# A change to a kernel

A Trainium2 kernel in raw Bass. Each change is traced through the code before it is run; then its result is given, and at the end why.

## The inputs

From the reference program:

~~~python
kernel_name = 'mk_recurrent_d2_jaxref_r8_6fe09d'
~~~

The reference program's inputs, by name, type and shape:

~~~text
L0_attn_x: float32 [2, 512, 256]
L0_attn_norm_scale: float32 [256]
L0_attn_in_proj_w: float32 [256, 1284]
L0_attn_conv_weight: float32 [4, 512]
L0_attn_conv_bias: float32 [512]
L0_attn_A_log: float32 [4]
L0_attn_dt_bias: float32 [4]
L0_attn_D: float32 [512]
L0_attn_out_proj_w: float32 [512, 256]
L0_ffn_gate_w: float32 [8, 256]
L0_ffn_fc1_w: float32 [8, 704, 256]
L0_ffn_fc2_w: float32 [8, 704, 256]
L0_ffn_proj_w: float32 [8, 256, 704]
L1_attn_Wq: float32 [2048, 256]
L1_attn_Wk: float32 [512, 256]
L1_attn_Wv: float32 [512, 256]
L1_attn_Wo: float32 [256, 2048]
L1_ffn_gamma: float32 [256]
L1_ffn_beta: float32 [256]
L1_ffn_weight: float32 [256, 256]
L1_ffn_bias: float32 [256]
L1_ffn_alpha: float32 [256]
~~~

## The kernel

This version passes the check below. Parts that the changes do not touch are left out, as marked.

~~~python
import concourse.bass as bass
from concourse import mybir
from contextlib import ExitStack
F32 = mybir.dt.float32
F32R = mybir.dt.float32r
BF16 = mybir.dt.bfloat16
U32 = mybir.dt.uint32
I32 = mybir.dt.int32
P = 128
BATCH, SEQ, C = 2, 512, 256
T = BATCH * SEQ
NT = T // P
TB = SEQ // P
KC = C // P
HALF = SEQ
# ... lines 16 to 27 left out
H, KVH, HD = 32, 8, 64
GQ = H // KVH
# ... lines 30 to 42 left out
NJ = 2 * T // P + E - 1
# ... lines 44 to 55 left out
TURNED = [[(0, 0, 0)], [(0, 1, 0), (0, 3, 3 * P)], [(1, 0, 0)], [(1, 1, 0), (1, 3, 3 * P)], [(0, 2, 0), (1, 2, 2 * P)]]
STEPS = 5 * PAIRS
# ... lines 58 to 64 stand in the diff
            own += [(n, 2, "S", r, k), (n, 4, "E", r, k), (n + LAG, 3, "T", r, k), (n + LAG + TO_V, 5, "A", r, k)]
        for h in range(2):
            own += [(5 * r + HEADS_AT[h], 5, "N", r, h)]
        own += [(5 * r + 4 + LAG + TO_V + 1, 1, "O", r, 0)]
    for b in range(BATCH):
        if kind != "first":
            own += [(10 * b + 2, 8, "Vh", b, 0), (10 * b + 3, 8, "Vl", b, 0)]
        for m in range(KC):
            own += [(10 * b + 9 + LAG + TO_V + 3 + m, 8.5, "W", b * KC + m, 0)]
    def half(i, n, slow):
        z = [(n, 8, "Q", i, 0), (n + 1, 8, "Q", i, 1), (n + 1, 8, "r", i, 0), (n + 2, 8, "r", i, 1), (n + 3, 6, "a", i, 0),
             (n + 4, 6, "a", i, 1), (n + 5, 8, "h", i, 0)]
# ... lines 77 to 88 stand in the diff
        ready += [(0, 1, "VQ", 0, 0)] + half(2, 3, 0) + half(3, 13, 0)
    ends = [(4 + 2 * n, 8.6, "Z", n, 0) for n in range(KC * BATCH)]
    lists = {"first": [(own, False), (ready, False)], "middle": [(own, True), (own, False), (ready, False)],
             "last": [(own, True), (own, False)], "tail": [(own, True), (ends, False)]}[kind]
    picked = [(n - late * STEPS, p, late, op, i, k) for at, late in lists for n, p, op, i, k in at if (n >= STEPS) == late]
    return [z[2:] for z in sorted(picked, key=lambda z: z[:2])]
def side_by_side():
    z = []
    for j in range(NJ + 1):
        at = 4 * j
# ... lines 99 to 105 left out
        if j > 0:
            z += [(at + 3.1, "PE", "P", j - 1), (at + 3.2, "DVE", "P", j - 1)]
        if 0 < j <= NJ - PICKED:
            z += [(at + 3.3, "POOL", "P", j - 1)]
    z += [(-2, "PE", "X", 0), (-1.9, "ACT", "X", 0)]
# ... lines 111 to 118 stand in the diff
        a = CHUNK_AT[c]
        z += [(a - 4, "POOL", "D", c), (a + 0.5, "PE", "F", c), (a + 1, "ACT", "F", c), (a + 1.5, "PE", "C", c), (a + 2, "ACT", "C", c),
              (a + 2.5, "DVE", "C", c), (a + 3, "POOL", "C", c), (a + 5.5, "PE", "Y", c), (a + 6.5, "DVE", "Y", c), (a + 7.4, "ACT", "O", c),
              (a + 8.4, "DVE", "L", c)]
# ... lines 123 to 130 left out
K_MOVES = 4 * 16
MIXED_IN = (6, 7, 5, 3)
def layered_kernel(nc, x, params, consts, select, rope, w_in, w_out, w_moe, w_moe_tail, w_qkv, w_o, w_sign, out):
# ... lines 134 to 137 left out
    with ctx:
# ... lines 139 to 142 left out
        bank = [ctx.enter_context(nc.psum_tensor(f"bank{i}", [P, HALF], F32)) for i in range(8)]
        cst = sb("cst", [P, NCONST])
        ident, upto, after = cst[:, 0:P], cst[:, P:2 * P], cst[:, 2 * P:3 * P]
        expert_no = cst[:, 3 * P:3 * P + E]
        ones = sb("ones", [P, P])
        par = sb("par", [P, NPARAM])
        x_tok = sb("x_tok", [P, NT, C])
        xnT = sb("xnT", [P, KC, T])
        sT = sb("sT", [P, KC, T])
        stats = sb("stats", [P, NT, 6])
        mv = sb("mv", [P, NT, 2])
        sv = sb("sv", [P, 10, NT])
        id_b = sb("id_b", [P, 4 * P], BF16)
        mask_b = sb("mask_b", [P, P], BF16)
        turns = sb("turns", [P, 3, SEQ])
        wsT = sb("wsT", [P, KC, C], BF16)
# ... lines 159 to 166 left out
        class Map:
            def __init__(self, at):
                self.at = at
            def __call__(self, name, shape, dt=F32):
                t = nc.alloc_sbuf_tensor_at(name, shape, dt, offset=self.at)
                self.at += sized(shape, dt)
                return t
# ... lines 174 to 197 left out
        first = Map(both.at)
# ... lines 199 to 279 left out
        wk0, wv0 = raw("wk0", [P, KC, 2 * P]), raw("wv0", [P, KC, KVH * HD])
        wk0_lo, wv0_lo = lower("wk0_lo", [P, KC, 2 * P], F32R), lower("wv0_lo", [P, KC, KVH * HD], F32R)
        wk0_hi, wv0_hi = upper("wk0_hi", [P, KC, 2 * P], F32R), upper("wv0_hi", [P, KC, KVH * HD], F32R)
        assert raw.at <= kv_at + 3 * KC * HALF * 2 and upper.at <= top_at
        last = Map(top_at - 3 * 2 * KC * KVH * HD * 4)
        q_mix = last("q_mix", [P, 2, 2, HALF])
# ... lines 286 to 288 left out
        attn = Map(low)
        xnT_hi = attn("xnT_hi", [P, KC, T], F32R)
        xnT_lo = attn("xnT_lo", [P, KC, T], F32R)
        prob = attn("prob", [P, 2, 2, NCOL])
        xn1 = attn("xn1", [P, NT, C])
# ... lines 294 to 305 left out
        q_hi = attn("q_hi", [P, 2, HALF], F32R)
        q_lo = attn("q_lo", [P, 2, HALF], F32R)
# ... lines 308 to 310 left out
        v_all = attn("v_all", [P, NT, KVH * HD])
        v_exp = attn("v_exp", [P, NT, HD])
        v_hi = attn("v_hi", [P, NT, 3 * HD], F32R)
        v_lo = attn("v_lo", [P, NT, 3 * HD], F32R)
        nmax = attn("nmax", [P, 2, 2, TB])
# ... lines 316 to 323 stand in the diff
        assert attn.at <= top_at - 3 * 2 * KC * KVH * HD * 4
        xn_rows = nc.dram_tensor("xn_rows", (T, C), F32, kind="Internal").ap()
        y_rows = nc.dram_tensor("y_rows", (2 * T + SLOTS, C), F32, kind="Internal").ap()
        k_rows = nc.dram_tensor("k_rows", (KVH, HD // 2, 2, T), F32, kind="Internal").ap()
        v_rows = nc.dram_tensor("v_rows", (T, KVH * HD), F32, kind="Internal").ap()
# ... lines 329 to 334 left out
        var_ready, root_ready, stat_ready, aggr_ready, xn_ready, h_ready, tr_full, hi_done, lo_done, ones_ready = sems(
            "var_ready root_ready stat_ready aggr_ready xn_ready h_ready tr_full hi_done lo_done ones_ready")
        w_hi_done, w_lo_done, dtb_full, dtb_taken, pr_full, pr_taken = sems(
# ... lines 338 to 342 left out
        y_full, state_full, state_ready, dx_ready, y_ready, y_hi_done, y_lo_done, s_full, s_part = sems(
# ... lines 344 to 356 left out
        sg_ready, back_full, x_ready, q_first, second_ready = sems("sg_ready back_full x_ready q_first second_ready")
        wcen_ready, wsign_ready, sign_ready, sign_full, ab_ready, g1_ready, mask_ready, vpad_ready = sems(
            "wcen_ready wsign_ready sign_ready sign_full ab_ready g1_ready mask_ready vpad_ready")
        k_scaled, turns_full, turns_ready, rp4_ready, wqhi_done, wqlo_done, wohi_done, wolo_done = sems(
            "k_scaled turns_full turns_ready rp4_ready wqhi_done wqlo_done wohi_done wolo_done")
        v_full, v_copied, kx_full, kx_roped, kadd_done, k_in, khi_done, klo_done, vhi_done, vlo_done = sems(
            "v_full v_copied kx_full kx_roped kadd_done k_in khi_done klo_done vhi_done vlo_done")
        qadd_done, qhi_done, qlo_done = sems("qadd_done qhi_done qlo_done")
        x_full = [sem(f"x{k}_full") for k in range(2)]
        x_roped = [sem(f"x{k}_roped") for k in range(2)]
# ... lines 367 to 370 left out
        k_out = [sem(f"k_out{i}") for i in range(3)]
# ... lines 372 to 376 left out
            def then(ins):
                n[0] += 1
                ins.then_inc(signal, 1)
                eng.wait_ge(signal, n[0])
            return then
        vec = nc.vector
        TT, TS, STT = vec.tensor_tensor, vec.tensor_scalar, vec.scalar_tensor_tensor
# ... lines 384 to 389 left out
        def _(sp):
# ... lines 391 to 441 left out
            for c in range(KC):
                for h in range(2):
                    load_wk(0, c, h, wk0[:, c, h * P:(h + 1) * P])
                sp.dma_start(wv0[:, c, :].rearrange("p (g d) -> p g d", d=HD),
                             w_qkv[:, :, c, (GQ + 1) * HD:(GQ + 2) * HD].rearrange("g p d -> p g d")).then_inc(kv_in, 16)
# ... lines 447 to 449 left out
            sp.wait_ge(s_part, TB)
            for n in range(NT // 2):
# ... lines 452 to 460 stand in the diff
                        sp.wait_ge(score_full, g * STEPS + (b * 10 + 10 - STEPS))
                    for i in range(2):
                        for h in range(2 if hh == 0 else 0, GQ):
                            sp.dma_start(qT[(at + i) * 32:(at + i + 1) * 32, b, h, :].bitcast(F32),
                                         src[h * 32:(h + 1) * 32, i, :].bitcast(F32)).then_inc(q_in[b], 16)
            def store_k(r, b):
                to = k_rows.rearrange("(r g) d i t -> r (g d) i t", r=2)[r, :, :, b * HALF:(b + 1) * HALF]
                sp.wait_ge(kadd_done, 4 * r + 2 * b + 2)
# ... lines 469 to 474 stand in the diff
                    src = k_rows[g, :, p % 2, b * HALF:(b + 1) * HALF] if g else k_mix(0, b)[0:32, p % 2, 0, :]
                    sp.dma_start(k_exp[p * 32:(p + 1) * 32, :], src).then_inc(k_in, 16)
            def load_v(g, b):
                sp.wait_ge(vlo_done, g * 2 + (b - 1))
                src = v_rows.rearrange("(t p) (g d) -> g p t d", p=P, d=HD)
                sp.dma_start(v_exp[:, b * TB:(b + 1) * TB, :], src[g, :, b * TB:(b + 1) * TB, :]).then_inc(v_in[b], 16)
            def load_wq(g):
                if g > 0:
                    sp.wait_ge(wqlo_done, g)
                for c in range(KC):
                    src = w_qkv[g, :, c, 0:GQ * HD]
                    for s in range(2):
                        sp.dma_start(wq_raw[:, c, s * P:(s + 1) * P].rearrange("p (h d) -> p h d", h=GQ),
                                     src.rearrange("p (h s d) -> p s h d", s=2, d=HD // 2)[:, s, :, :]).then_inc(wq_in, 16)
# ... lines 489 to 498 left out
            def store_v(b):
                sp.wait_ge(v_copied, (b + 1) * TB)
                sp.dma_start(v_rows.rearrange("(t p) n -> p t n", p=P)[:, b * TB:(b + 1) * TB, :],
                             v_all[:, b * TB:(b + 1) * TB, :]).then_inc(v_out[b], 16)
            sp.wait_ge(kadd_done, 2)
            spread_k(0, 0)
# ... lines 505 to 514 stand in the diff
            sp.wait_ge(k_out[1], 16)
# ... lines 516 to 522 stand in the diff
            spread_k(1, 1)
            load_v(1, 1)
            load_wo(1)
            def group(g, more):
# ... lines 527 to 539 left out
            for b in range(BATCH):
                sp.wait_ge(x_ready, NT // 2 + (b + 1) * TB // 2)
                ts = slice(b * TB, (b + 1) * TB)
# ... lines 543 to 545 left out
        def _(dve):
            then = stepper(dve, vstep)
            def norm_stats(src, ready=None):
                for t in range(NT):
                    if ready:
                        ready(t)
                    vec.bn_stats(stats[:, t, :], src[:, t, :]).then_inc(stat_ready, 1)
                norm_spread()
            def norm_spread():
                dve.wait_ge(stat_ready, NT * norms[0] + NT)
                for t in range(NT):
                    ins = vec.bn_aggr(mv[:, t, :], stats[:, t, :])
                    ins.then_inc(aggr_ready, 1)
                dve.wait_ge(aggr_ready, NT * norms[0] + NT)
# ... lines 560 to 582 stand in the diff
            vec.memset(zeros, 0.0).then_inc(ones_ready, 1)
            then(vec.memset(chosen[:, NT, :], 0.0))
            vec.memset(ptl[0:TAIL, :, :], 0.0).then_inc(pad_zero, 1)
            dve.wait_ge(pool_ready, 5)
            vec.tensor_copy(count_f[:, :], count_i[:, :]).then_inc(counts_ready, 1)
            norm_stats(x_tok, lambda t: dve.wait_ge(x_in[t // TB], 16))
# ... lines 589 to 645 left out
            def place_tokens():
                tiles, first, start, upto_e, step = (per_e[:, i, :] for i in range(5))
# ... lines 648 to 783 left out
            for engine, op, n in side_by_side():
# ... lines 785 to 808 left out
                elif op == "sum":
                    dve.wait_ge(pair_in[n], 32)
                    TT(gy(0, n), gy(0, n), gy(1, n), ALU.add).then_inc(table_ready, 1)
# ... lines 812 to 817 left out
                elif op == "O":
                    residual(n)
# ... lines 820 to 844 stand in the diff
                dve.wait_ge(hi_done, KC * BATCH + k + 1)
                TT(xnT_lo[:, c, cs], bank[k][:, :], xnT_hi[:, c, cs].bitcast(F32), ALU.subtract).then_inc(lo_done, 1)
            def rope_part(mix, x, k):
                TT(mix[:, 0, k, :], x, turns[:, k, :], ALU.mult)
                return TT(mix[:, 1, 1 - k, :], x, turns[:, 2 * (1 - k), :], ALU.mult)
            def rope_k(r, b, k, bk):
                dve.wait_ge(kx_full, 4 * r + 2 * b + k + 1)
                rope_part(k_mix(r, b), bk[:, :], k).then_inc(kx_roped, 1)
            def lower_v(g, b):
                ts = slice(b * TB, (b + 1) * TB)
                dve.wait_ge(vhi_done, g * 2 + (b + 1))
                src = v_all[:, ts, 0:HD] if g == 0 else v_exp[:, ts, :]
                TT(v_lo[:, ts, HD:2 * HD], src, v_hi[:, ts, HD:2 * HD].bitcast(F32), ALU.subtract).then_inc(vlo_done, 1)
# ... lines 858 to 862 left out
            def attend(now, steps):
                for late, op, i, k in steps:
# ... lines 865 to 867 left out
                    if op == "S":
                        bk = bank[(i + k) % 2]
# ... lines 870 to 879 left out
                    elif op == "N":
                        dve.wait_ge(exp_done, q * 5 + (HEADS_AT[k] + 2))
                        vec.reciprocal(rinv[:, i % 2, k, :], rsum[:, i % 2, k, :]).then_inc(rinv_ready, 1)
                    elif op == "T":
                        b_ = (i + k) % 4
                        dve.wait_ge(phi_done, u + 1)
                        TT(p_lo[:, b_, :], bank[2 + b_ % 2][:, :], p_hi[:, b_, :].bitcast(F32), ALU.subtract).then_inc(plo_done, 1)
# ... lines 887 to 892 stand in the diff
                        cs = slice(b * HALF, (b + 1) * HALF)
                        dve.wait_ge(wo_full, g * (BATCH * KC) + (i + 2))
                        if g == 0:
                            vec.tensor_copy(sT[:, m, cs], bank[6 + m][:, :]).then_inc(w_added[m], 1)
                        else:
# ... lines 898 to 933 stand in the diff
                    attend(gp * 2 + (1 + a), schedule("middle"))
            attend(KVH - 1, schedule("last"))
# ... lines 936 to 943 left out
            for n in range(NT // 2):
                dve.wait_ge(back_full, n + 1)
                xt2 = x_tok[:, 2 * n:2 * n + 2, :]
                TT(xt2, xt2, bank[n][:, :].rearrange("p (t c) -> p t c", c=C), ALU.add).then_inc(x_ready, 1)
# ... lines 948 to 956 stand in the diff
            actv(w_in_hi[:, :, :], w_in_sb[:, :, :], ACT.Copy).then_inc(w_hi_done, 1)
            act.wait_ge(par_in, 16)
            act.wait_ge(cst_in, 16)
            for k in range(2 * KC * BATCH):
                b, c = k // KC % BATCH, k % KC
                cs = slice(b * HALF, (b + 1) * HALF)
                act.wait_ge(tr_full, k + 1)
# ... lines 964 to 981 left out
            for n, (b, kind, m) in enumerate(PROJS):
                cs = slice(b * HALF, (b + 1) * HALF)
                bk = bank[2 + n % 6]
# ... lines 985 to 1061 left out
                elif op == "O":
                    upper_y(n)
# ... lines 1064 to 1077 stand in the diff
                    act.wait_ge(x_full[1], g * 2)
                actv(wq_hi[:, :, :], wq_raw[:, :, :], ACT.Copy).then_inc(wqhi_done, 1)
            def copy_v(t):
                act.wait_ge(v_full, t + 1)
                actv(v_all[:, t, :], bank[t // TB * 2 + t % 2][:, :], ACT.Copy).then_inc(v_copied, 1)
            def upper_q(now, i):
                hh = now * 2 + i
                act.wait_ge(qadd_done, hh * 2 + 2)
# ... lines 1086 to 1091 stand in the diff
                if not (isinstance(now, int) and now * STEPS + i * 10 - 10 <= 0):
                    act.wait_ge(score_full, now * STEPS + (i * 10 - 10))
                actv(kT[:, i % 2, 0, :], k_exp[:, :], ACT.Copy).then_inc(khi_done, 1)
            def attend(now, steps):
                for late, op, i, k in steps:
# ... lines 1097 to 1099 left out
                    if op == "E":
                        bk = bank[(i + k) % 2]
# ... lines 1102 to 1109 stand in the diff
                        ins.then_inc(exp_done, 1)
                    elif op == "T":
# ... lines 1112 to 1114 left out
                        actv(p_hi[:, b_, :], bank[2 + b_ % 2][:, :], ACT.Copy).then_inc(phi_done, 1)
# ... lines 1116 to 1127 left out
                    elif op == "KW":
                        act.wait_ge(kv_in, 160)
                        actv(wk_raw[:, :, :], wk_raw[:, :, :], ACT.Copy, scale=HD ** -0.5).then_inc(k_scaled, 1)
                        act.wait_ge(k_scaled, 2)
                        actv(wk_hi[:, :, :], wk_raw[:, :, :], ACT.Copy).then_inc(w_hi_done, 1)
                    elif op == "h":
# ... lines 1134 to 1139 stand in the diff
                        act.wait_ge(av_done, now * STEPS + (10 * i - 6))
                        actv(v_hi[:, ts, HD:2 * HD], v_exp[:, ts, :], ACT.Copy).then_inc(vhi_done, 1)
                    elif op == "F":
                        act.wait_ge(second_ready, 1)
                        actv(xn2[:, i, :], xn1[:, i, :], ACT.Copy, scale=sv[:, 5, i:i + 1]).then_inc(h_ready, 1)
                    elif op == "G":
                        b, c = i // KC, i % KC
                        act.wait_ge(tr_full, 3 * KC * BATCH + i + 1)
                        actv(signT[:, c, b * HALF:(b + 1) * HALF], bank[6 + i % 2][:, :], ACT.Sign, scale=col("gamma", c),
                             bias=col("beta", c)).then_inc(sign_ready, 1)
                    elif op == "Z":
                        m, s = i // 2, i % 2
# ... lines 1152 to 1181 stand in the diff
            for gp in range(KVH // 2 - 1):
                for a in range(2):
# ... lines 1184 to 1187 left out
        def _(gp_):
            GT = pool.tensor_tensor
# ... lines 1190 to 1232 left out
            for engine, op, n in side_by_side():
# ... lines 1234 to 1236 left out
                    first_tap(1, n)
                elif op == "D":
# ... lines 1239 to 1248 stand in the diff
                    gp_.wait_ge(row_taken, n + 1)
                    pool.indirect_dma_start(out=y_rows, out_offset=bass.IndirectOffsetOnAxis(ap=to_row[:, n:n + 1], axis=0),
                                            in_=y_row[:, n % 2, :], in_offset=None).then_inc(row_out[n % 2], 16)
            gp_.wait_ge(row_full, NJ)
            for v in (v_hi, v_lo):
                for z in (0, 2):
                    pool.memset(v[:, :, z * HD:(z + 1) * HD].bitcast(F32), 0.0).then_inc(vpad_ready, 1)
# ... lines 1256 to 1261 left out
            def add_k(r, b, k):
                mix = k_mix(r, b)
                gp_.wait_ge(kx_roped, 4 * r + 2 * b + 2)
                GT(mix[:, k, 0, :], mix[:, k, 0, :], mix[:, k, 1, :], ALU.add).then_inc(kadd_done, 1)
            def attend(now, steps):
                for late, op, i, k in steps:
                    g = now - 1 if late else now
                    q = g * PAIRS + i
                    hh = now * 2 + i
                    if op == "N":
                        gp_.wait_ge(rinv_ready, q * 2 + (k + 1))
# ... lines 1273 to 1276 left out
                    elif op == "VO":
                        gp_.wait_ge(wohi_done, g + 1)
# ... lines 1279 to 1285 stand in the diff
                        gp_.wait_ge(qhi_done, hh + 1)
                        GT(q_lo[:, k, :], q_mix[:, k, 0, :], q_hi[:, k, :].bitcast(F32), ALU.subtract).then_inc(qlo_done, 1)
                    elif op == "Kl":
                        lower_k(hh, i % 2)
                    elif op == "KW":
                        gp_.wait_ge(w_hi_done, 4)
# ... lines 1292 to 1303 stand in the diff
                    attend(gp * 2 + (1 + a), schedule("middle"))
            attend(KVH - 1, schedule("last"))
            attend(KVH, schedule("tail"))
        @block.tensor
        def _(pe):
            def tr(dst, src):
                return nc.tensor.transpose(dst, src, ident)
# ... lines 1311 to 1315 left out
            for k in range(2 * KC * BATCH):
                b, c = k // KC % BATCH, k % KC
                src, ready = (h_tok, h_ready) if k < KC * BATCH else (xn_tok, xn_ready)
# ... lines 1319 to 1354 left out
            for n, (b, kind, m) in enumerate(PROJS):
                cs = slice(b * HALF, (b + 1) * HALF)
                at = {"gate": m * P, "ssm": DI + m * P, "B": B0, "C": C0}[kind]
                bk = bank[2 + n % 6]
# ... lines 1359 to 1383 left out
            def scan_front(c):
                ts = slice(c * P, (c + 1) * P)
# ... lines 1386 to 1481 left out
            def sum_pair(n):
                dst = bank[MIXED_IN[n]]
                pe.wait_ge(table_ready, 4 + PICKED + n + 1)
                mm(dst[:, :], ident, gy(0, n), start=True, stop=False)
                for i in range(PICKED):
                    j = NJ - PICKED + i
                    pe.wait_ge(row_taken, j + 1)
                    for t in range(2):
                        to = dst[:, t * C:(t + 1) * C]
                        mm(to, picks[:, i, 2 * n + t, :], y_low[:, (j - PICKED) % XR, :], start=False, stop=False)
                        ins = mm(to, picks[:, i, 2 * n + t, :], y_up[:, j % 2, :], start=False, stop=i == PICKED - 1 and t == 1)
                ins.then_inc(mixed, 1)
            pe.wait_ge(xend_ready, NT)
# ... lines 1495 to 1519 stand in the diff
                    ins = split3(dst, w_h(c), w_l(c), xnT_hi[:, c, cs], xnT_lo[:, c, cs], c == 0, c == KC - 1)
                return ins
            def make_q(hh, b, k):
                on_rows(bank[6 + k][:, :], lambda c: wq_hi[:, c, k * P:(k + 1) * P], lambda c: wq_lo[:, c, k * P:(k + 1) * P], b).then_inc(x_full[k], 1)
            def make_k(r, b, k, bk):
                w_h, w_l = (wk_hi, wk_lo) if r else (wk0_hi, wk0_lo)
                on_rows(bk[:, :], lambda c: w_h[:, c, k * P:(k + 1) * P], lambda c: w_l[:, c, k * P:(k + 1) * P], b).then_inc(kx_full, 1)
            def make_v(t):
                if t % TB > 1:
                    pe.wait_ge(v_copied, t - 1)
                ts = slice(t * P, (t + 1) * P)
                for c in range(KC):
                    ins = split3(bank[t // TB * 2 + t % 2][:, :], xnT_hi[:, c, ts], xnT_lo[:, c, ts], wv0_hi[:, c, :], wv0_lo[:, c, :],
                                 c == 0, c == KC - 1)
                ins.then_inc(v_full, 1)
            def attend(now, steps, held):
                for late, op, i, k in steps:
# ... lines 1537 to 1543 left out
                    if op == "S":
# ... lines 1545 to 1548 left out
                        if k == 0 and i % 2 == 0:
                            pe.wait_ge(klo_done, now * 2 + (b + 1))
                        pe.wait_ge(exp_done, u + 1)
                        for h, j, at in SCORES[k]:
                            n = (j + 1) * P
                            dst = bank[(i + k) % 2][:, at:at + n]
                            qs = qT[:, b, 2 * (i % 2) + h, j * P:(j + 1) * P]
                            mm(dst, qs, kT[:, b, 0, 0:n], start=(h, j, at) == SCORES[k][0], stop=False)
                            mm(dst, qs, kT[:, b, 1, 0:n], start=False, stop=False)
# ... lines 1558 to 1564 stand in the diff
                        for h, j, at in TURNED[k]:
                            for r in range(j, TB):
                                ins = tr(bank[2 + (i + k) % 2][:, at + (r - j) * P:at + (r - j + 1) * P],
                                         prob[:, i % 2, h, POFF[r] + j * P:POFF[r] + (j + 1) * P])
                        ins.then_inc(pt_full, 1)
                    elif op == "A":
# ... lines 1571 to 1576 stand in the diff
                        for h, j, at in TURNED[k]:
                            n = (TB - j) * P
                            dst = bank[4 + i % 2][:, j * P:j * P + n]
                            vs = slice(HD, 3 * HD) if h == 0 else slice(0, 2 * HD)
                            last = k == 4 and h == 1
# ... lines 1582 to 1584 left out
                    elif op == "W":
# ... lines 1586 to 1591 left out
                                         o_hi[:, b, c, :], o_lo[:, b, c, :], c == 0, c == 1)
                        ins.then_inc(wo_full, 1)
# ... lines 1594 to 1609 stand in the diff
                        if i > 1:
                            pe.wait_ge(g1_ready, i - 1)
                        for c in range(KC):
                            ins = mm(bank[i % 2][:, :], wsT[:, c, m * P:(m + 1) * P], signT[:, c, s * HALF:(s + 1) * HALF],
# ... lines 1614 to 1644 stand in the diff
                for a in range(2):
                    now = gp * 2 + (1 + a)
                    attend(now, schedule("middle"), [(x_roped[k], now * 2 + 2) for k in range(2)])
            attend(KVH - 1, schedule("last"), [(x_roped[k], KVH * 2) for k in range(2)])
            pe.wait_ge(exp_done, KVH * STEPS + 2)
            pe.wait_ge(turns_ready, 2)
            attend(KVH, schedule("tail"), [(w_added[m], (KVH - 1) * BATCH) for m in range(KC)])
            for n in range(NT // 2):
                pe.wait_ge(sg_ready, KC * (n // (TB // 2) + 1))
                for j in range(2 * KC):
                    t, m = 2 * n + j // KC, j % KC
                    ins = tr(bank[n][:, j * P:(j + 1) * P], sT[:, m, t * P:(t + 1) * P])
# ... lines 1657 to 1662 left out
    after = p[:, None] > p[None, :]
# ... lines 1664 to 1698 left out
    cut = FULL * P
# ... lines 1700 to 1719 left out
~~~

## The check

Each version is built for the chip and then run in the instruction-level simulator with its race detector on. The run must end, and the outputs must be finite and agree with the reference within bounds. A version can fail by a data race, a semaphore race, a deadlock, NaN or inf, wrong values, a read of memory that it has not written, or a refusal by the build. The simulator fills memory that was never written with NaN and refuses most reads of bytes that still belong to an earlier tile. The race detector takes semaphore waits and drains, with what follows from them, as order. Queue order serves between TensorE's matmuls and transposes, except in the row-tile case below; on another engine it does not order a compute instruction's write after an earlier compute instruction's read, whatever the distance. It also counts as data races, when nothing orders them, two engines on one PSUM bank and 32-partition quadrant, reads included; two matmuls from different row tiles of one tiling mode into one bank and quadrant; and two Pool instructions in which different Q7 cores both read or both write the same 16 partitions, the cores being counted from each operand's start partition. A wait on an engine's compute instruction covers its earlier compute instructions. Most reads of SBUF or PSUM bytes last written under another tensor's name are refused, padding included.

## Change 1, to the kernel above

~~~diff
--- before.py
+++ after.py
@@ -58,7 +58,8 @@
 LAG = 6
 TO_V = 2
 def schedule(kind):
-    own = [(14, 0, "VO", 0, 0), (1, 8, "Kh", 1, 0), (2, 6, "Kl", 1, 0)]
+    own = [(14, 0, "VO", 0, 0)]
+    own += [(7, 8, "Kh", 1, 0), (8, 6, "Kl", 1, 0)] if kind == "first" else [(1, 8, "Kh", 1, 0), (2, 6, "Kl", 1, 0)]
     for r in range(PAIRS):
         for k in range(5):
             n = 5 * r + k
@@ -77,12 +78,16 @@
         return z + [(n + 6, 6, "l", i, 0), (n + 6 + slow, 6, "l", i, 1)]
     ready = [(11, 8, "Kh", 2, 0), (12, 6, "Kl", 2, 0)]
     if kind == "first":
-        ready += [(0, 7, "KW", 0, 0), (3, 0, "VQ", 0, 0)] + half(1, 0, 1) + half(2, 7, 0) + half(3, 13, 0)
+        ready += [(5, 7, "KW", 0, 0), (3, 0, "VQ", 0, 0)] + half(1, 0, 0) + half(2, 7, 0) + half(3, 13, 0)
+        ready += [(1, 8.9, "R2", 0, 0), (1, 8.6, "V1", 0, 0), (6, 8.6, "V1", 1, 0)]
+        for k in range(2):
+            ready += [(1 + k, 8.1, "K1", 1, k), (2 + k, 8.1, "R1", 1, k), (3 + k, 6.1, "A1", 1, k)]
+        ready += [(2 + t - TB, 8.3, "Vp", t, 0) for t in range(TB, NT)]
         for b in range(BATCH):
-            n = 3 + 7 * b
+            n = 8 + 6 * b
             for k in range(2):
                 ready += [(n + k, 8.2, "Kq", b, k), (n + k + 1, 8.2, "Kr", b, k), (n + k + 4, 6.2, "Ka", b, k)]
-        ready += [(1 + t, 8.95, "F", t, 0) for t in range(NT)]
+        ready += [(3 + t, 8.95, "F", t, 0) for t in range(NT)]
         for k in range(KC * BATCH):
             ready += [(16 + k // 2, 8.4, "G", k, 0)]
     else:
@@ -111,8 +116,8 @@
     for m in range(NCH):
         z += [(7 + 4 * m, "POOL", "tap", m), (8 + 4 * m, "DVE", "taps", m), (10 + 4 * m, "ACT", "xs", m)]
     z += [(-6 + 0.1 * j, "POOL", "X", j) for j in range(XR - 1)]
-    z += [(4 * NJ - 1.4, "ACT", "kv", 0), (4 * NJ - 1.3, "POOL", "kv", 0)]
-    z += [(4 * NJ + 0.1 * n, "DVE", "sum", n) for n in range(NT // 2)]
+    z += [(4 * NJ + 0.5, "ACT", "kv", 0)]
+    z += [(4 * NJ + 4 * (n // BATCH) + 0.1 * n, "DVE", "sum", n) for n in range(NT // 2)]
     z += [(42.6 + 6 * i, "DVE", "pick", i) for i in range(PICKED)]
     z += [(25.6, "DVE", "signs", 0), (33.6, "ACT", "signs", 0), (-1, "ACT", "masks", 0)]
     for c in range(NT):
@@ -316,8 +321,11 @@
         rsum = attn("rsum", [P, 2, 2, TB])
         rinv = attn("rinv", [P, 2, 2, TB])
         o_hi = attn("o_hi", [P, 2, 2, HALF], F32R)
+        k1_mix = Map(attn.at)("k1_mix", [P, 2, 2, HALF])
         o_lo = attn("o_lo", [P, 2, 2, HALF], F32R)
         def k_mix(r, b):
+            if r == 0 and b:
+                return k1_mix[:, :, :, :]
             if r == 0:
                 return prob[:, b, :, :].rearrange("p h n -> p (h n)")[:, 0:4 * HALF].rearrange("p (i j n) -> p i j n", i=2, j=2)
             return v_all[:, b * TB:(b + 1) * TB, :].rearrange("p (i j) n -> p i j n", i=2)
@@ -452,9 +460,9 @@
                 for k in range(2):
                     sp.dma_start(gy(k, n).rearrange("p (t c) -> p t c", c=C), yv[:, k, 2 * n:2 * n + 2, :]).then_inc(pair_in[n], 16)
             sp.wait_ge(s_part, NT)
-            def move_q(g, b):
+            def move_q(g, b, parts=(0, 1)):
                 hh = g * 2 + b
-                for src, done in ((q_hi, qhi_done), (q_lo, qlo_done)):
+                for src, done in [((q_hi, qhi_done), (q_lo, qlo_done))[i] for i in parts]:
                     at = 0 if src is q_hi else 2
                     sp.wait_ge(done, hh + 1 if at == 0 else hh * 2 + 2)
                     if at == 0 and g > 0:
@@ -469,6 +477,8 @@
                 sp.dma_start(to, k_mix(r, b)[:, :, 0, :]).then_inc(k_out[2 if r else b], 16)
             def spread_k(g, b):
                 hh = g * 2 + b
+                if hh < 2:
+                    sp.wait_ge(kadd_done, 2 * b + 2)
                 if hh > 0:
                     sp.wait_ge(klo_done, hh)
                 for p in range(4):
@@ -505,10 +515,12 @@
             store_k(0, 0)
             move_q(0, 0)
             store_v(0)
+            load_wq(1)
+            move_q(0, 1, (0,))
+            spread_k(0, 1)
             store_k(0, 1)
-            spread_k(0, 1)
+            move_q(0, 1, (1,))
             store_v(1)
-            load_wq(1)
             for b in range(BATCH):
                 sp.wait_ge(v_out[b], 16)
             sp.wait_ge(k_out[0], 16)
@@ -516,7 +528,6 @@
             spread_k(1, 0)
             load_v(1, 0)
             load_wq(2)
-            move_q(0, 1)
             store_k(1, 0)
             move_q(1, 0)
             store_k(1, 1)
@@ -560,23 +571,23 @@
                 norms[0] += 1
             norms = [0]
             roots = [0]
-            def rsqrt_asked(src, eps):
-                TS(root_arg, src, eps, None, ALU.add).then_inc(var_ready, 1)
-            def rsqrt_made(dst, ready=None):
+            def rsqrt_asked(src, eps, ts=slice(0, NT)):
+                TS(sv[:, 0, ts], src, eps, None, ALU.add).then_inc(var_ready, 1)
+            def rsqrt_made(dst, ready=None, ts=slice(0, NT)):
+                arg, more, to = sv[:, 0, ts], sv[:, 3, ts], dst[:, ts]
                 roots[0] += 1
                 dve.wait_ge(root_ready, roots[0])
-                then(vec.reciprocal(dst, root))
-                then(TT(sv[:, 3, :], root_arg, dst, ALU.mult))
-                then(TT(sv[:, 3, :], sv[:, 3, :], dst, ALU.mult))
-                then(TS(sv[:, 3, :], sv[:, 3, :], -0.5, 1.5, ALU.mult, ALU.add))
+                then(vec.reciprocal(to, sv[:, 2, ts]))
+                then(STT(out=more, in0=to, scalar=-0.5, in1=arg, op0=ALU.mult, op1=ALU.mult))
+                then(TT(more, more, to, ALU.mult))
+                last = STT(out=to, in0=more, scalar=1.5, in1=to, op0=ALU.add, op1=ALU.mult)
                 if ready:
-                    TT(dst, dst, sv[:, 3, :], ALU.mult).then_inc(ready, 1)
+                    last.then_inc(ready, 1)
                 else:
-                    then(TT(dst, dst, sv[:, 3, :], ALU.mult))
+                    then(last)
             def rsqrt(dst, src, eps):
                 rsqrt_asked(src, eps)
                 rsqrt_made(dst)
-            root_arg, root = sv[:, 0, :], sv[:, 2, :]
             rstd, rrms = sv[:, 4, :], sv[:, 5, :]
             vec.memset(ones[:, :], 1.0).then_inc(ones_ready, 1)
             vec.memset(ssm[:, :, 0:TAPS - 1], 0.0).then_inc(ones_ready, 1)
@@ -820,25 +831,24 @@
             def add_pair(n):
                 xt2 = x_tok[:, 2 * n:2 * n + 2, :]
                 dve.wait_ge(gated, n + 1)
-                dve.wait_ge(s_part, NT)
+                dve.wait_ge(s_part, 2 * n + 2)
                 then(TT(gate_y(n), gate_y(n), s_tok[:, 2 * n:2 * n + 2, :], ALU.mult))
                 TT(xt2, xt2, gate_y(n), ALU.add).then_inc(x_ready, 1)
             def pair_stats(n):
                 dve.wait_ge(x_ready, n + 1)
                 for t in (2 * n, 2 * n + 1):
                     vec.bn_stats(stats[:, t, :], x_tok[:, t, :]).then_inc(stat_ready, 1)
-            for n in range(NT // 2):
-                add_pair(n)
-                if n > 0:
-                    pair_stats(n - 1)
-            pair_stats(NT // 2 - 1)
-            norm_spread()
-            rsqrt(rstd, mv[:, :, 1], 1e-5)
-            for t in range(NT):
-                TS(xn1[:, t, :], x_tok[:, t, :], mv[:, t, 0:1], rstd[:, t:t + 1], ALU.subtract, ALU.mult).then_inc(xn_ready, 1)
-            then(TT(sv[:, 6, :], mv[:, :, 1], rstd, ALU.mult))
-            then(TT(sv[:, 6, :], sv[:, 6, :], rstd, ALU.mult))
-            rsqrt_asked(sv[:, 6, :], 1e-5)
+            def half_norm(b):
+                ts = slice(b * TB, (b + 1) * TB)
+                dve.wait_ge(stat_ready, NT + (b + 1) * TB)
+                for t in range(b * TB, (b + 1) * TB):
+                    vec.bn_aggr(mv[:, t, :], stats[:, t, :]).then_inc(aggr_ready, 1)
+                dve.wait_ge(aggr_ready, NT + (b + 1) * TB)
+                rsqrt_asked(mv[:, ts, 1], 1e-5, ts)
+            def half_rows(b):
+                rsqrt_made(rstd, None, slice(b * TB, (b + 1) * TB))
+                for t in range(b * TB, (b + 1) * TB):
+                    TS(xn1[:, t, :], x_tok[:, t, :], mv[:, t, 0:1], rstd[:, t:t + 1], ALU.subtract, ALU.mult).then_inc(xn_ready, 1)
             def lower_norm(k):
                 b, c = k // KC, k % KC
                 cs = slice(b * HALF, (b + 1) * HALF)
@@ -887,6 +897,9 @@
                     elif op == "O":
                         b, m = i // 2, i % 2
                         dve.wait_ge(ohi_done, q + 1)
+                        if q == 0:
+                            dve.wait_ge(k_out[1], 16)
+                            dve.wait_ge(k_in, 2 * K_MOVES)
                         TT(o_lo[:, b, m, :], bank[4 + m][:, :], o_hi[:, b, m, :].bitcast(F32), ALU.subtract).then_inc(olo_done, 1)
                     elif op == "W":
                         b, m = i // KC, i % KC
@@ -898,36 +911,59 @@
                             TT(sT[:, m, cs], sT[:, m, cs], bank[6 + m][:, :], ALU.add).then_inc(w_added[m], 1)
                     elif op == "r":
                         rope_q(now * 2 + i, k)
+                    elif op == "a" and now == 0 and i == 1 and k == 0:
+                        dve.wait_ge(x_roped[1], 2)
+                        TT(q_mix[:, :, 0, :], q_mix[:, :, 0, :], q_mix[:, :, 1, :], ALU.add).then_inc(qadd_done, 2)
+                    elif op == "R1":
+                        rope_k(0, i, k, bank[4 + k])
+                    elif op == "R2":
+                        rsqrt_made(rrms, second_ready)
+                    elif op == "V1":
+                        dve.wait_ge(vpad_ready, 4)
+                        lower_v(0, i)
                     elif op == "Vl":
                         lower_v(now, i)
                     elif op == "Kr":
                         if k == 0:
                             dve.wait_ge(v_out[i], 16)
                         rope_k(1, i, k, bank[6 + k])
-            dve.wait_ge(turns_ready, 1)
-            dve.wait_ge(vpad_ready, 4)
+            def lower_wk():
+                dve.wait_ge(w_hi_done, 3)
+                TT(wk0_lo[:, :, :], wk0[:, :, :], wk0_hi[:, :, :].bitcast(F32), ALU.subtract).then_inc(w_lo_done, 1)
+            lower_wk()
+            add_pair(0)
+            add_pair(1)
+            pair_stats(0)
+            pair_stats(1)
+            half_norm(0)
+            add_pair(2)
+            half_rows(0)
+            add_pair(3)
             lower_norm(0)
             lower_norm(1)
+            dve.wait_ge(turns_ready, 1)
             for k in range(2):
                 rope_k(0, 0, k, bank[4 + k])
             for k in range(2):
                 rope_q(0, k)
             dve.wait_ge(x_roped[1], 1)
             TT(q_mix[:, :, 0, :], q_mix[:, :, 0, :], q_mix[:, :, 1, :], ALU.add).then_inc(qadd_done, 2)
-            lower_norm(2)
+            pair_stats(2)
+            pair_stats(3)
+            half_norm(1)
+            half_rows(1)
+            then(TT(sv[:, 6, :], mv[:, :, 1], rstd, ALU.mult))
+            then(TT(sv[:, 6, :], sv[:, 6, :], rstd, ALU.mult))
+            rsqrt_asked(sv[:, 6, :], 1e-5)
             dve.wait_ge(qhi_done, 1)
             for i in range(2):
                 for h in range(2):
                     hs = slice(h * 32, (h + 1) * 32)
                     ins = TT(qT[(2 + i) * 32:(3 + i) * 32, 0, h, :], q_mix[hs, i, 0, :], q_hi[hs, i, :].bitcast(F32), ALU.subtract)
             ins.then_inc(q_first, 1)
+            lower_norm(2)
             lower_norm(3)
             TT(q_lo[:, :, :], q_mix[:, :, 0, :], q_hi[:, :, :].bitcast(F32), ALU.subtract).then_inc(qlo_done, 2)
-            for k in range(2):
-                rope_k(0, 1, k, bank[4 + k])
-            rsqrt_made(rrms, second_ready)
-            for b in range(BATCH):
-                lower_v(0, b)
             attend(0, schedule("first"))
             for gp in range(KVH // 2 - 1):
                 for a in range(2):
@@ -948,9 +984,9 @@
         @block.scalar
         def _(act):
             actv = nc.scalar.activation
-            def root(n):
+            def root(n, ts=slice(0, NT)):
                 act.wait_ge(var_ready, n + 1)
-                actv(sv[:, 2, :], sv[:, 0, :], ACT.Sqrt).then_inc(root_ready, 1)
+                actv(sv[:, 2, ts], sv[:, 0, ts], ACT.Sqrt).then_inc(root_ready, 1)
             root(0)
             root(1)
             act.wait_ge(w_in_in, 16)
@@ -1064,14 +1100,13 @@
             for n in range(NT // 2):
                 act.wait_ge(mixed, n + 1)
                 actv(gate_y(n), gate_y(n), ACT.Silu).then_inc(gated, 1)
-                if n == 1:
-                    act.wait_ge(turns_full, 1)
-                if n > 0:
-                    ins = actv(turns[:, n - 1, :], bank[n - 1][:, :], ACT.Copy)
-            ins.then_inc(turns_ready, 1)
             actv(sv[:, 8, :], ones[:, 0:NT], ACT.Sqrt)
-            act.wait_ge(turns_full, 2)
-            actv(wsT[:, :, :], bank[4][:, :].rearrange("p (k o) -> p k o", k=KC), ACT.Copy).then_inc(turns_ready, 1)
+            def turned():
+                act.wait_ge(turns_full, 2)
+                actv(wsT[:, :, :], bank[4][:, :].rearrange("p (k o) -> p k o", k=KC), ACT.Copy)
+                for i in range(3):
+                    ins = actv(turns[:, i, :], bank[i][:, :], ACT.Copy)
+                ins.then_inc(turns_ready, 1)
             def split_wq(g):
                 act.wait_ge(wq_in, g * 64 + 64)
                 if not (isinstance(g, int) and g == 0):
@@ -1086,6 +1121,11 @@
                 if i > 0:
                     act.wait_ge(q_in[(i - 1) % 2], q_moved((i - 1) % 2, now + (i + 1) // 2))
                 actv(q_hi[:, :, :], q_mix[:, :, 0, :], ACT.Copy).then_inc(qhi_done, 1)
+            def first_v(b):
+                ts = slice(b * TB, (b + 1) * TB)
+                act.wait_ge(vpad_ready, 4)
+                act.wait_ge(v_copied, (b + 1) * TB)
+                actv(v_hi[:, ts, HD:2 * HD], v_all[:, ts, 0:HD], ACT.Copy).then_inc(vhi_done, 1)
             def upper_k(now, i):
                 hh = now * 2 + i
                 act.wait_ge(k_in, hh * K_MOVES + K_MOVES)
@@ -1102,8 +1142,8 @@
                         act.wait_ge(max_ready, u + 1)
                         if k == 0 and (not isinstance(g, int) or q > 1):
                             act.wait_ge(pt_full, q * 5 - 5)
-                        if k == 0 and isinstance(g, int) and q < 2:
-                            act.wait_ge(k_out[q], 16)
+                        if k == 0 and q == 0:
+                            act.wait_ge(k_out[0], 16)
                         for h, j, at in SCORES[k]:
                             ins = actv(prob[:, i % 2, h, POFF[j]:POFF[j] + (j + 1) * P], bk[:, at:at + (j + 1) * P], ACT.Exp,
                                        bias=nmax[:, i % 2, h, j:j + 1], accum_out=rsum[:, i % 2, h, j:j + 1])
@@ -1134,6 +1174,10 @@
                         upper_q(now, i)
                     elif op == "Kh":
                         upper_k(now, i)
+                    elif op == "Vp":
+                        copy_v(i)
+                    elif op == "V1":
+                        first_v(i)
                     elif op == "Vh":
                         ts = slice(i * TB, (i + 1) * TB)
                         act.wait_ge(v_in[i], now * 16)
@@ -1152,30 +1196,29 @@
                         act.wait_ge(sign_full, i + 1)
                         actv(g1T[:, m, s * HALF:(s + 1) * HALF], bank[i % 2][:, :], ACT.Silu,
                              scale=col("alpha", m), bias=ab[:, m:m + 1]).then_inc(g1_ready, 1)
-            root(2)
+            def upper_norm(b):
+                for c in range(KC):
+                    act.wait_ge(tr_full, 2 * KC * BATCH + b * KC + c + 1)
+                    actv(xnT_hi[:, c, b * HALF:(b + 1) * HALF], bank[b * KC + c][:, :], ACT.Copy).then_inc(hi_done, 1)
+            root(2, slice(0, TB))
             split_wq(0)
-            for k in range(KC * BATCH):
-                b, c = k // KC, k % KC
-                act.wait_ge(tr_full, 2 * KC * BATCH + k + 1)
-                actv(xnT_hi[:, c, b * HALF:(b + 1) * HALF], bank[k][:, :], ACT.Copy).then_inc(hi_done, 1)
-            root(3)
-            actv(sv[:, 8, :], ones[:, 0:NT], ACT.Exp)
+            turned()
+            upper_norm(0)
             copy_v(0)
             copy_v(1)
             upper_q(0, 0)
+            root(3, slice(TB, NT))
+            upper_k(0, 0)
             for i in range(2):
                 for h in range(2):
                     hs = slice(h * 32, (h + 1) * 32)
                     ins = actv(qT[i * 32:(i + 1) * 32, 0, h, :], q_mix[hs, i, 0, :], ACT.Copy)
             ins.then_inc(q_first, 1)
-            upper_k(0, 0)
-            for t in range(2, NT):
-                copy_v(t)
-            act.wait_ge(vpad_ready, 4)
-            for b in range(BATCH):
-                ts = slice(b * TB, (b + 1) * TB)
-                act.wait_ge(v_copied, (b + 1) * TB)
-                actv(v_hi[:, ts, HD:2 * HD], v_all[:, ts, 0:HD], ACT.Copy).then_inc(vhi_done, 1)
+            copy_v(2)
+            copy_v(3)
+            upper_norm(1)
+            root(4)
+            actv(sv[:, 8, :], ones[:, 0:NT], ACT.Exp)
             act.sem_inc(exp_done, 2)
             act.wait_ge(ab_ready, 1)
             attend(0, schedule("first"))
@@ -1239,10 +1282,6 @@
                     decay(n)
                 elif op == "C":
                     mixes(n)
-                elif op == "kv":
-                    gp_.wait_ge(w_hi_done, 3)
-                    GT(wv0_lo[:, :, :], wv0[:, :, :], wv0_hi[:, :, :].bitcast(F32), ALU.subtract)
-                    GT(wk0_lo[:, :, :], wk0[:, :, :], wk0_hi[:, :, :].bitcast(F32), ALU.subtract).then_inc(w_lo_done, 1)
                 elif op == "X":
                     fetch(n)
                 elif op == "P":
@@ -1279,7 +1318,7 @@
                         GT(wo_lo[:, :, :], wo_raw[:, :, :], wo_hi[:, :, :].bitcast(F32), ALU.subtract).then_inc(wolo_done, 1)
                     elif op == "VQ":
                         split_wq(now + 1)
-                    elif op == "a":
+                    elif op == "a" and hh != 1:
                         gp_.wait_ge(x_roped[1], hh + 1)
                         GT(q_mix[:, k, 0, :], q_mix[:, k, 0, :], q_mix[:, k, 1, :], ALU.add).then_inc(qadd_done, 1)
                     elif op == "l":
@@ -1292,12 +1331,14 @@
                         GT(wk_lo[:, :, :], wk_raw[:, :, :], wk_hi[:, :, :].bitcast(F32), ALU.subtract).then_inc(w_lo_done, 1)
                     elif op == "Ka":
                         add_k(1, i, k)
+                    elif op == "A1":
+                        add_k(0, i, k)
+            gp_.wait_ge(xn_ready, NT + TB)
+            GT(wv0_lo[:, :, :], wv0[:, :, :], wv0_hi[:, :, :].bitcast(F32), ALU.subtract).then_inc(w_lo_done, 1)
             split_wq(0)
             for k in range(2):
                 add_k(0, 0, k)
             lower_k(0, 0)
-            for k in range(2):
-                add_k(0, 1, k)
             attend(0, schedule("first"))
             for gp in range(KVH // 2 - 1):
                 for a in range(2):
@@ -1495,25 +1536,32 @@
             pe.wait_ge(y_ready, NT)
             sum_pair(0)
             sum_pair(1)
+            pe.wait_ge(s_part, NT)
+            sum_pair(2)
+            sum_pair(3)
             pe.wait_ge(rp4_ready, 3)
             for i in range(3):
                 for t in range(TB):
                     ins = tr(bank[i][:, t * P:(t + 1) * P], rp4[:, i, t, :, :].rearrange("p h d -> p (h d)"))
             ins.then_inc(turns_full, 1)
-            pe.wait_ge(s_part, NT)
-            sum_pair(2)
-            sum_pair(3)
             pe.wait_ge(wsign_ready, KC)
             for k in range(KC):
                 for m in range(KC):
                     ins = tr(bank[4][:, (k * KC + m) * P:(k * KC + m + 1) * P], wsg[:, m, k * P:(k + 1) * P])
             ins.then_inc(turns_full, 1)
-            def turn_norm(k, ready, bk):
+            def turn_norm(k, bk):
                 b, c = k // KC, k % KC
-                pe.wait_ge(ready, (NT if ready is h_ready else NT) + (b + 1) * TB)
+                pe.wait_ge(h_ready, NT + (b + 1) * TB)
                 for t in range(TB):
                     ins = tr(bk[:, t * P:(t + 1) * P], xn1[:, b * TB + t, c * P:(c + 1) * P])
                 ins.then_inc(tr_full, 1)
+            def turn_half(b):
+                for t in range(TB):
+                    pe.wait_ge(xn_ready, NT + b * TB + t + 1)
+                    for c in range(KC):
+                        ins = tr(bank[b * KC + c][:, t * P:(t + 1) * P], xn1[:, b * TB + t, c * P:(c + 1) * P])
+                        if t == TB - 1:
+                            ins.then_inc(tr_full, 1)
             def on_rows(dst, w_h, w_l, b):
                 cs = slice(b * HALF, (b + 1) * HALF)
                 for c in range(KC):
@@ -1558,7 +1606,14 @@
                         lo, moved = MASKS[k]
                         mm(bank[(i + k) % 2][:, lo:HALF], mask_b[:, :], id_b[:, moved:moved + HALF - lo], start=False,
                            stop=True).then_inc(score_full, 1)
+                    elif op == "K1":
+                        pe.wait_ge(kx_roped, 2)
+                        make_k(0, i, k, bank[4 + k])
+                    elif op == "Vp":
+                        make_v(i)
                     elif op == "T":
+                        if q < 2 and k == 0:
+                            pe.wait_ge(v_copied, NT)
                         if k in (0, 2):
                             pe.wait_ge(prob_ready, q * 2 + (1 if k == 0 else 2))
                         pe.wait_ge(plo_done, u + 1)
@@ -1571,6 +1626,8 @@
                         pe.wait_ge(plo_done, u + 3)
                         if k == 0:
                             pe.wait_ge(olo_done, q + 1)
+                            if q < 2:
+                                pe.wait_ge(kx_roped, 4)
                             if i % 2 == 0:
                                 pe.wait_ge(vlo_done, g * 2 + (b + 1))
                         b_ = (i + k) % 4
@@ -1594,16 +1651,18 @@
                         held[m] = (w_added[m], g * BATCH + (b + 1))
                     elif op == "Q":
                         hh = now * 2 + i
+                        if hh == 1:
+                            pe.wait_ge(lo_done, 2 * KC * BATCH)
                         if k == 0 and i % 2 == 0:
                             pe.wait_ge(wqlo_done, now + (i // 2 + 1))
                         make_q(hh, i % 2, k)
                         held[k] = (x_roped[k], hh + 1)
                     elif op == "Kq":
-                        pe.wait_ge(w_lo_done, 5)
+                        pe.wait_ge(w_lo_done, 6)
                         make_k(1, i, k, bank[6 + k])
                         held[k] = (kx_roped, 4 + 2 * i + k + 1)
                     elif op == "G":
-                        turn_norm(i, h_ready, bank[6 + i % 2])
+                        turn_norm(i, bank[6 + i % 2])
                         held[i % 2] = (sign_ready, i + 1)
                     elif op == "Z":
                         m, s = i // 2, i % 2
@@ -1614,31 +1673,25 @@
                                      start=c == 0, stop=c == KC - 1)
                         ins.then_inc(sign_full, 1)
             pe.wait_ge(turns_ready, 1)
-            for k in range(KC * BATCH):
-                turn_norm(k, xn_ready, bank[k])
+            turn_half(0)
             pe.wait_ge(lo_done, KC * BATCH + 2)
             pe.wait_ge(w_lo_done, 4)
-            pe.wait_ge(turns_ready, 2)
+            pe.wait_ge(x_ready, NT // 2)
             for k in range(2):
                 make_k(0, 0, k, bank[4 + k])
             pe.wait_ge(wqlo_done, 1)
             for k in range(2):
                 make_q(0, 0, k)
+            pe.wait_ge(w_lo_done, 5)
             for t in range(TB):
                 make_v(t)
-            pe.wait_ge(lo_done, 2 * KC * BATCH)
-            pe.wait_ge(kx_roped, 2)
-            for k in range(2):
-                make_k(0, 1, k, bank[4 + k])
-            for t in range(TB, NT):
-                make_v(t)
+            turn_half(1)
             pe.sem_inc(plo_done, 2)
             pe.sem_inc(olo_done, 2)
             pe.sem_inc(av_done, 4)
             pe.sem_inc(wo_full, 1)
             pe.wait_ge(mask_ready, 2)
-            pe.wait_ge(v_copied, NT)
-            pe.wait_ge(kx_roped, 4)
+            pe.wait_ge(v_copied, TB)
             attend(0, schedule("first"), [(x_roped[k], 1) for k in range(2)])
             pe.wait_ge(sign_ready, KC * BATCH)
             for gp in range(KVH // 2 - 1):
~~~

### Trace

1. Inventory, in diff order.
- `schedule`: "first" moves Kh/Kl 1 to steps 7/8, KW to 5, Kq to 8 and 14, F to 3+t, and adds R2, V1, K1, R1, A1, Vp.
- `side_by_side`: ACT "kv" moves to 4*NJ+0.5, the Pool "kv" entry goes, and sums 2 and 3 come later.
- `k1_mix` is laid over `o_lo`.
- SP: `move_q` takes parts, `spread_k` waits `kadd_done`, and `load_wq(1)`, `spread_k(0, 1)` and `move_q(0, 1)` are reordered.
- DVE: rsqrt takes slices and uses STT; the norm is done by halves. `lower_wk` and the hh=1 q add move here from Pool, and "O" gains waits on `k_out[1]` and `k_in`.
- ACT: the `turns` and `wsT` copies are merged in `turned()`; there are roots 2, 3 and 4, plus `first_v` and `upper_norm`.
- Pool: `wv0_lo` is written after `xn_ready`; A1 is added.
- PE: sums 2/3 precede the rp4 transposes; `turn_half`, K1 and Vp are new, and several waits change (`turns_ready`, `x_ready`, `w_lo_done`, `v_copied`, `kx_roped`).

2. Is `k1_mix` safe over `o_lo`? `Map(attn.at)` is taken before `o_lo` is allocated, and both are 2*2*512*4 = 8192 bytes. R1 writes it, A1 adds in it after `kx_roped` 4, and SP reads it after `kadd_done` 4. DVE's first "O" (step 13) waits `k_out[1]` 16 and `k_in` 128. The third spread, which could add to `k_in`, waits `klo_done` 2, itself behind `k_in` 128. So both readers are finished before `o_lo` overwrites the bytes. What else lay there earlier is in lines left out.

3. Does `w_lo_done` >= 4 have two possible sources? DVE's `lower_wk` takes it from 3 to 4. Pool's wv0 increment first waits `gp_.wait_ge(xn_ready, NT + TB)` = 12, raised by `half_rows(0)`, later on DVE than `lower_wk`. Order is 4, 5, and KW gives 6, which is what Kq waits for.

4. Roots. `rsqrt_asked` for half 0 gives `var_ready` 3, half 1 gives 4, and sv[6] gives 5. ACT runs root(2), root(3), root(4). DVE waits 3, 4, then 5 in R2. ACT's root(3) sits after `upper_q(0, 0)`, which needs `qadd_done` 2, issued on DVE before `half_norm(1)`. No cycle. The STT form computes (y*-0.5)*a, then times y, then (+1.5)*y, the same Newton step.

5. PSUM in the norm. `MIXED_IN` = (6, 7, 5, 3). `turn_half(0)` uses banks 0 and 1 after `turns_ready` 1, which follows every `turned()` copy on ACT, bank 4 included. `make_k` in banks 4/5, `make_q` in 6/7 and `turn_half(1)` in 2/3 come after `pe.wait_ge(x_ready, NT // 2)`, so DVE has finished with the gated sums. `make_v(0..3)` in banks 0/1 follow `lo_done` 6. All ordered.

6. Attention banks. Q(1,0) at step 0 waits `lo_done` 8, so K1 (steps 1, 2) and Vp (2 to 5) find xnT half 1 split and banks 2/3 read. K1 waits `kx_roped` 2. T at step 6 waits `v_copied` 8 before reusing banks 2/3, and A at step 8 waits `kx_roped` 4 before reusing 4/5. S uses banks 0/1 behind `v_copied` 4. These hold.

7. Does SP block ACT? ACT's split of wq 1 at step 3 needs `wq_in` 128, and `load_wq(1)` now stands before the `move_q(0, 1, (0,))` that waits `qhi_done` 2 from step 5. Kh 1 at step 7 needs `k_in` 128, from a spread behind `qhi_done` 2 and `kadd_done` 4 (step 4). The lo part waits `qlo_done` 4 from step 6. No cycle there.

8. The DVE q add: `op == "a" and now == 0 and i == 1 and k == 0` raises `qadd_done` from 2 to 4; Pool skips both entries through `hh != 1`. `upper_q` waits 4. The count matches. For Kr over `v_all`, DVE waits `v_out`, and its own earlier `lower_v` reads are covered through later `plo_done` increments that PE waits on before Kq.

9. Removed increments: who still waits on `turns_ready`? Before, the copies of `turns` gave 1 and the `wsT` copy gave `.then_inc(turns_ready, 1)`, total 2. Now `turned()` issues the `wsT` activation with no increment, then three `turns` copies, and only `ins.then_inc(turns_ready, 1)` on the last. `turned()` is called once, between `split_wq(0)` and `upper_norm(0)`. The total is 1.
Waits: DVE `turns_ready` 1 is met. PE's 1 before `turn_half(0)` is met. The diff deletes PE's `turns_ready` 2 before `make_k(0, 0, ...)`. Another remains untouched: after `attend(KVH - 1, schedule("last"), ...)` the tensor queue has `pe.wait_ge(exp_done, KVH * STEPS + 2)` and then `pe.wait_ge(turns_ready, 2)`, ahead of `attend(KVH, schedule("tail"), ...)`.

10. Could anything else supply the second unit? In the old code the printed increments were exactly two, and the deleted wait for 2 guarded the read of bank 4 before `make_k` overwrote it. An extra earlier increment in unseen lines would have made that guard early. No printed added line increments it again. So PE stands at the value 1 for ever.

11. Consequence: the tail never starts on PE. The last W and all Z matmuls are not issued, `sign_full` stays at 0, and ACT waits in "Z" for `sign_full` 1. The final transposes never raise `back_full`; DVE waits on `back_full` 1, and SP waits on `x_ready` 6. The run cannot end.

12. Remaining places. `add_pair` now waits `s_part` 2n+2; the writer of `s_tok` is left out. `half_rows(0)` writes `xn1` possibly while PE still reads rp4 and wsg; their addresses are left out too. The longer life of wk0 and wv0 against `xn2` and `k1_mix` likewise cannot be settled here.

13. Weighing: the layout questions in steps 2 and 12 are only possible races. The wait for `turns_ready` 2 against a single increment is certain on every schedule. The forecast is a hang, with PE stopped before the tail.

Verdict before the run: it deadlocks (chance of passing: 4 in 100).

### Result

The version deadlocked.

~~~text
DeadlockException: Deadlock detected!
simulate(): machine quiescent with 21 timeline(s) still parked — deadlock:
  core 0 I-11592: parked on SemWait { wait: SyncWait { sync_type: semaphore, id: 210, ant_name: Some("turns_ready"), wait_mode: sem_ge_imm, wait_value: Some(2), wait_reg: None }, receive_overhead_ns: 12 }
  core 0 I-2165: parked on SemWait { wait: SyncWait { sync_type: semaphore, id: 197, ant_name: Some("x_ready"), wait_mode: sem_ge_imm, wait_value: Some(6), wait_reg: None }, receive_overhead_ns: 0 }
  core 0 I-4133: parked on SemWait { wait: SyncWait { sync_type: semaphore, id: 250, ant_name: Some("phi_done"), wait_mode: sem_ge_imm, wait_value: Some(155), wait_reg: None }, receive_overhead_ns: 7 }
[cut]
~~~

## Trying a fix

Steps 9 to 11 found this: the message's `turns_ready` wait for 2 is PE's before the tail, where one printed increment remains. SP's `x_ready` 6 follows. One completion increment of 2 after all four copies restores the total for every waiter, left-out ones included.

~~~diff
--- before.py
+++ after.py
@@ -1107,5 +1107,5 @@
                 for i in range(3):
                     ins = actv(turns[:, i, :], bank[i][:, :], ACT.Copy)
-                ins.then_inc(turns_ready, 1)
+                ins.then_inc(turns_ready, 2)
             def split_wq(g):
                 act.wait_ge(wq_in, g * 64 + 64)
~~~

The last `turns` copy follows the `wsT` copy on ACT, so its completion covers all four, and the value 2 meets both the early waits for 1 and the tail's wait for 2. An increment of 2 is already used for `qadd_done`. No space or order changes. The risk is a race or stale-tile fault in the left-out layout, which the hang may have hidden; the run did reach the tail, which weighs against a refused read before it. Chance of passing: 77 in 100.

The patched version passed the check.

The pass confirms that the missing unit of `turns_ready` was the only fault that the check finds; the patched version was not run on a chip. The patch cures it and gives up no overlap and no part of the change. Lowering the tail's wait to 1 would also do, since the one increment follows all four copies. That left-out lines hold further waiters was a guess, on which the patch does not depend.

## Why change 1 failed

The rule that decides comes from the code: a wait for at least 2 needs increments that sum to 2. Before the change the scalar queue gave two, after the `turns` copies and after the `wsT` copy, and every printed wait for 2 could be met. The Trainium skill's "Debugging Trainium Hangs" lists an unsatisfiable semaphore wait as a cause of kernel hangs, so a chip would hang too (not run).

The trace in hindsight. The forecast was right, and by the right cause: step 9 counted one increment against the surviving wait for 2, and step 10 argued that no other source supplied a unit.

Step 11 is false in part. "DVE waits on `back_full` 1": the message shows `phi_done` 155 parked, likely the wait of DVE's first late "T" in the tail, ahead of the `back_full` loop. "ACT waits in "Z" for `sign_full` 1": with `phi_done` short of 155, ACT had not finished its own first late "T", which sorts before every "Z". The step's `x_ready` 6 for SP is right.

The layout doubts of steps 2 and 12 rest on left-out lines. The patched version has the same layout and passes the check, which settles them for the simulator only.

To carry over. When two signalled copies are merged under one increment, recount the semaphore's final value and search each queue to its end for waits above the new value, since deleting the nearest such wait may leave a later one.
